# A change to a kernel

A Trainium2 kernel in raw Bass. Each change is traced through the code before it is run; then its result is given, and at the end why.

## The inputs

The reference program's inputs, by name, type and shape:

~~~text
x: float32 [16, 256, 256]
cond_256: float32 [16, 64]
cond_64: float32 [16, 64]
mask_SxS_bk1: bool [256, 256]
L0_cond_input_basis: float32 [64, 256]
L0_cond_mode_to_rank: float32 [64, 64]
L0_cond_output_basis: float32 [64, 256]
L1_cond_Wq: float32 [256, 256]
L1_cond_Wk: float32 [256, 256]
L1_cond_Wv: float32 [256, 256]
L1_cond_Wo: float32 [256, 256]
L1_cond_g1w: float32 [256, 64]
L1_cond_g1b: float32 [256]
L1_cond_b1w: float32 [256, 64]
L1_cond_b1b: float32 [256]
L1_cond_g2w: float32 [256, 64]
L1_cond_g2b: float32 [256]
L1_cond_b2w: float32 [256, 64]
L1_cond_b2b: float32 [256]
L1_cond_gate_w: float32 [1024, 256]
L1_cond_hid_w: float32 [1024, 256]
L1_cond_out_w: float32 [256, 1024]
L2_cond_Wqkv: float32 [768, 256]
L2_cond_bqkv: float32 [768]
L2_cond_Wout: float32 [256, 256]
L2_cond_bout: float32 [256]
L2_cond_Wc1: float32 [256, 320]
L2_cond_bc1: float32 [256]
L2_cond_Wc2: float32 [16, 256]
L2_cond_bc2: float32 [16]
L2_cond_We1: float32 [256, 64]
L2_cond_be1: float32 [256]
L2_cond_We2: float32 [256, 256]
L2_cond_be2: float32 [256]
L2_cond_ln_g: float32 [256]
L2_cond_ln_b: float32 [256]
L3_cond_Wq: float32 [256, 256]
L3_cond_Wk: float32 [256, 256]
L3_cond_Wv: float32 [256, 256]
L3_cond_Wo: float32 [256, 256]
L3_cond_rms_scale: float32 [256]
L3_cond_Wc: float32 [512, 64]
L3_cond_bc: float32 [512]
~~~

## The kernel

This version passes the check below. Parts that the changes do not touch are left out, as marked.

~~~python
from contextlib import ExitStack
import numpy as np
import concourse.bass as bass
from concourse import mybir
F32 = mybir.dt.float32
F32R = mybir.dt.float32r
BF16 = mybir.dt.bfloat16
ALU = mybir.AluOpType
ACT = mybir.ActivationFunctionType
AX = mybir.AxisListType.X
P = 128
NBATCH, S, D = 16, 256, 256
H, HD = 16, 16
TC, DC = S // P, D // P
C = 64
HC = C // 2
CA = C + 1
# ... lines 18 to 22 left out
PBUF = 6
MORE = 4
# ... lines 25 to 36 stand in the diff
        "smax": -13.9, "pv": (8.6, 16.5), "neg": (-5.91, 2.20), "max": (-5.61, 2.5), "xT": -26.2, "q": -24.49,
        "stack": (-23.72, -22.05, -15.9, -16.11), "k": -23.39, "v": -11.23, "tok": 18.5, "load": -30, "coh1": -11.96,
        "coh2": -10.66, "coh3": -10.31, "vsum": 1.0, "sumv": 20.5, "field": 20.98, "oT": 22.3, "wo": 26.25},
    3: {
        "smax": -13.9, "pv": (8.6, 16.5), "neg": (-5.90, 2.08), "max": (-5.6, 2.38), "xT": -26.2, "q": -24.5,
# ... lines 42 to 48 stand in the diff
BIG = -1e30
SHIFT = 96
SCORE_ROWS, SHIFTED_ROWS = SHIFT, SHIFT + 2
G1, B1, G2, B2, C1, SPEC, RANK, FIELD, SILU = 0, 2, 4, 6, 8, 10, 11, 12, 14
NV = 15
class Event:
    def __init__(self, sem, per, base=0):
        self.sem, self.per, self.base = sem, per, base
    def at(self, b, k):
        return b * self.per + (k + self.base)
    def after(self, batches):
        return Event(self.sem, self.per, self.base + batches * self.per)
class Ring:
    def __init__(self, sem, banks):
        self.sem, self.banks, self.index, self.read = sem, banks, {}, []
    def add(self, use, event, b, k):
# ... lines 65 to 68 left out
    def wait_filled(self, eng, *use):
        eng.wait_ge(self.sem, self.index[use] + 1)
        return self.bank(*use)
    def wait_free(self, pe, *use):
        u = self.index[use] - len(self.banks)
        if u >= 0:
            event, b, k = self.read[u]
            pe.wait_ge(event.sem, event.at(b, k))
        return self.bank(*use)
def plan(layer, pv):
    out = [(h, "probs", h) for h in range(H)]
    for what, at in (SLOT[layer] | {"pv": pv}).items():
        if what == "smax":
            out += [(at + h, what, h) for h in range(H)]
        elif what in ("ffn", "down"):
# ... lines 84 to 101 left out
    ring, place, before, last = list(range(PBUF)), {}, {}, {}
# ... lines 103 to 111 left out
def cond_resid_kernel(nc, ins, out):
    with ExitStack() as ctx:
        def sb(name, shape, dt=F32):
            return ctx.enter_context(nc.sbuf_tensor(name, shape, dt))
        def sem(name):
            return ctx.enter_context(nc.semaphore(name))
        banks = [ctx.enter_context(nc.psum_tensor(f"bank{i}", [P, 512], F32)) for i in range(8)]
        pv_bank, acc_bank = banks[6], banks[7]
        n_probs = PBUF * TC * S
        work = sb("work", [P, n_probs + 4 * S + HMBUF * S])
        probs = work[:, 0:n_probs + MORE * TC * S].rearrange("p (h t s) -> p h t s", h=PBUF + MORE, t=TC)
        place, before = probs_buffers()
        class Carver:
            def __init__(self, flat):
                self.flat, self.at = flat, 0
            def __call__(self, shape):
                size = int(np.prod(shape[1:]))
                piece = self.flat[0:shape[0], self.at:self.at + size]
                self.at += size
                if len(shape) == 2:
# ... lines 132 to 138 stand in the diff
        ident = sb("ident", [P, P])
        ident_bf = sb("ident_bf", [P, P], BF16)
        below = setup([HC, HC])
        ones = sb("ones", [P, P])
        raw, raw_t, raw_t2 = setup([C, C]), setup([HC, C]), setup([HC, C])
        cond_a = sb("cond_a", [CA, NBATCH])
        cond_w = setup([CA, 10, P])
        we1 = setup([CA, D])
        we2 = setup([P, DC, D])
# ... lines 148 to 154 stand in the diff
        wqkvo3 = w_hid[:, :, :].rearrange("p a (b d) -> p (a b) d", d=D).rearrange("p (m c) d -> p m c d", c=DC)
        wqkv = {1: wqkvo1, 2: wqkvo1, 3: wqkvo3}
        w_out = {1: wqkvo1[:, 3], 2: w_gate[:, :, 0:D], 3: wqkvo3[:, 3]}
        w_down = sb("w_down", [P, FC, D])
        w_c1 = sb("w_c1", [P, DC, D])
        w_c2 = sb("w_c2", [P, DC, H])
        bqk = sb("bqk", [P, 4])
# ... lines 162 to 168 stand in the diff
        half = sb("half", [P, TC])
        guard = sb("guard", [P, TC])
        xres = sb("xres", [P, NBATCH, TC, D])
        cvec = sb("cvec", [P, NV, NBATCH])
        qs = [sb(f"qs{i}", [P, H, S], F32R) for i in range(2)]
# ... lines 174 to 181 stand in the diff
        rowmax = sb("rowmax", [P, TC, H])
        negs = [sb(f"negs{u}", [P, TC, 2 * HALF], F32R) for u in range(DC)]
        nm = [sb(f"nm{u}", [2 * HALF, S], F32R) for u in range(DC)]
        rz = sb("rz", [P, TC, H])
        on = sb("on", [P, TC, D])
        ot = sb("ot", [P, DC, S])
        stat = sb("stat", [P, 3, TC])
# ... lines 189 to 206 stand in the diff
        turned = setup([HC, C])
        sgn, twice = setup([C, C]), setup([C, 1])
        mtr = sb("mtr", [P, P])
        keys_left = xn
        vsum = xn[:, 0, :]
        a1 = setup([P, DC, NBATCH])
# ... lines 213 to 230 stand in the diff
        th_ok, act1_ok, hm_ok = ev("th_ok", FC), ev("act1_ok", FC), ev("hm_ok", FC)
        c1_ok, zz_ok, ez_ok, coh_ok = ev("c1_ok", DC), ev("zz_ok", 1), ev("ez_ok", 1), ev("coh_ok", 3)
# ... lines 233 to 236 left out
        head = Ring(sem("head_full"), banks[0:2])
# ... lines 238 to 240 left out
        class Layer:
# ... lines 242 to 257 left out
            def banks_of(self, what, k):
# ... lines 259 to 264 left out
                if what == "tok":
                    return [(head, f"tok{t}", self.on, t + 1) for t in range(TC)]
                if what == "ffn":
# ... lines 268 to 274 stand in the diff
        for n in LAYERS:
            lay[n] = Layer(n, lay.get(n - 1))
        L3 = lay[3]
        for n, what, k, b in schedule("tensor"):
# ... lines 279 to 284 left out
        def rows(name, n):
            return ins[name].rearrange("(a d) -> a d", a=1).to_broadcast([n, ins[name].shape[0]])
# ... lines 287 to 296 stand in the diff
        mark = {}
        block = ctx.enter_context(nc.Block())
        @block.vector
        def _(dve):
            count = [0]
            def link(a):
                count[0] += 1
                a.then_inc(s_vch, 1)
                dve.wait_ge(s_vch, count[0])
            def eliminate(name):
                for j in range(HC - 1):
                    part = slice(j, HC + j + 1)
# ... lines 309 to 339 left out
            def once(what):
                if what == "ortho":
                    dve.wait_ge(s_q, 1)
                    dve.tensor_copy(mtr[0:C, HC:C], banks[3][0:C, 0:HC]).then_inc(s_mtr, 1)
                    dve.wait_ge(s_first_half, 1)
# ... lines 345 to 347 left out
                    dve.wait_ge(s_sign, 1)
                    link(dve.tensor_scalar(twice[:], banks[4][0:C, 0:1], 0.0, 2.0, ALU.is_ge, ALU.mult))
# ... lines 350 to 398 stand in the diff
                    dve.tensor_scalar(fs[:, 5:6], fs[:, 4:5], -1.0, None, ALU.mult).then_inc(s_top, 1)
                if what == "shares":
# ... lines 401 to 409 stand in the diff
                    if what in ONCE:
# ... lines 411 to 417 stand in the diff
                        dve.wait_ge(inv1.sem, inv1.at(b, 1))
                        for t in range(TC):
                            dve.tensor_scalar(xn[:, t, :], xres[:, b, t, :], stat[:, 2, t:t + 1], None, ALU.mult).then_inc(xn_ok.sem, 1)
                    if what in ("q", "k"):
# ... lines 422 to 429 left out
                        else:
                            part = slice(DC * side, DC * (side + 1))
# ... lines 432 to 463 left out
                    if what == "neg":
                        top = rowmax[:, :, HALF * k:HALF * (k + 1)]
# ... lines 466 to 474 left out
                    if what == "tok":
                        grids = []
                        for t in range(TC):
                            grids.append(head.wait_filled(dve, n, b, f"tok{t}")[:, :].rearrange("p (u i w) -> p u i w", u=DC, w=HW))
                            dve.reciprocal(rz[:, t, :].rearrange("p (u i) -> p u i", u=DC), grids[t][:, :, :, HD]).then_inc(L.rz.sem, 1)
                        dve.wait_ge(L.rz.sem, L.rz.at(b, TC))
                        if n == 2:
                            dve.tensor_tensor(rz[:, :, :].rearrange("p t (u i) -> p t u i", u=DC), rz[:, :, :].rearrange("p t (u i) -> p t u i", u=DC),
# ... lines 483 to 488 stand in the diff
                        for t in range(TC):
                            dve.tensor_tensor(on[:, t, :].rearrange("p (i u d) -> p u i d", u=DC, d=HD), grids[t][:, :, :, 0:HD],
# ... lines 491 to 531 left out
                    if what == "resid":
# ... lines 533 to 538 left out
                        for t in range(TC):
                            dve.scalar_tensor_tensor(y[:, t, :], acc_bank[:, t * D:(t + 1) * D], statb[:, 2, t:t + 1], mod_a[:], ALU.mult, ALU.mult).then_inc(mod_sum.sem, 1)
# ... lines 541 to 544 left out
        def _(sp):
# ... lines 546 to 555 stand in the diff
                    src = rows(name, P)
                sp.dma_start(tile[:], src).then_inc(s_ld[1], 16)
            def steps_of(n):
                L = lay[n]
                def step(what, k, b, par):
                    if what == "load" and n == 2 and b == 0:
                        sp.wait_ge(L.vp.sem, L.vp.at(0, 0))
                        sp.dma_start(wqkvo1[:, 0:3], ins["wqkvo2"][:, 0:3]).then_inc(s_ld[2], 16)
                    if what == "field" and n == 2 and b == 0:
                        sp.wait_ge(hm_ok.sem, hm_ok.at(NBATCH, 0))
                        sp.dma_start(w_out[2], ins["wqkvo2"][:, 3]).then_inc(s_ld[3], 16)
                        sp.dma_start(wqkvo3, ins["wqkvo3"]).then_inc(s_ld[3], 16)
                    if what == "load" and n == 1:
# ... lines 569 to 575 stand in the diff
                        u, side = k // 2, k % 2
                        dst, first = (qs, ks)[side][par][:, HALF * u:HALF * (u + 1), :], DC * side + u
                        done = L.stacked[u]
                        def stack(part, row):
                            sp.dma_start(dst[HD * row:HD * (row + 1)].bitcast(F32), part[:, first, :].bitcast(F32)).then_inc(done.sem, 16)
                        if not (n == 1 and b < 2):
                            sp.wait_ge(L.probs.sem, L.probs.at(b - 2, HALF * (u + 1)))
                        sp.wait_ge(L.qk_hi.sem, L.qk_hi.at(b, side + 1))
# ... lines 584 to 587 left out
                    if what == "max":
                        sp.wait_ge(L.nm.sem, L.nm.at(b, k + 1))
                        sp.dma_start(qs[par][SHIFT:SHIFT + 2, HALF * k:HALF * (k + 1), :].bitcast(F32), nm[k][:].bitcast(F32)).then_inc(L.shifted[k].sem, 16)
                    if what == "resid":
                        sp.wait_ge(L3.x_new.sem, L3.x_new.at(b, 1))
                        sp.dma_start(out[b].rearrange("(t p) d -> p t d", p=P), xres[:, b, :, :]).then_inc(stored.sem, 16)
                return step
            run_layers("sync", steps_of)
# ... lines 596 to 624 stand in the diff
                        rsqrt(b, statb, sq2, ms2, inv2)
                        pool.tensor_tensor(xres[:, b, :, :], xres[:, b, :, :], y[:], ALU.add).then_inc(xy_ok.sem, 1)
                    if what == "wo" and n == 2:
                        pool.wait_ge(attn2_ok.sem, attn2_ok.at(b, 1))
                        pool.tensor_tensor(xres[:, b, :, :], xres[:, b, :, :], y[:], ALU.add).then_inc(L.x_new.sem, 1)
# ... lines 630 to 642 left out
                def rsqrt(b, st, sq, ms, inv):
                    pool.wait_ge(sq.sem, sq.at(b, TC))
                    pool.tensor_tensor(st[:, 1, :], st[:, 0, :], guard[:], ALU.add).then_inc(ms.sem, 1)
                    pool.wait_ge(ms.sem, ms.at(b, 1))
                    pool.tensor_tensor(st[:, 2, :], st[:, 1, :], half[:], ALU.pow).then_inc(inv.sem, 1)
# ... lines 648 to 650 left out
        @block.scalar
# ... lines 652 to 676 stand in the diff
                            act.wait_ge(s_rank, 1)
                        act.activation(h_rank[:], t[:, 0:S], ACT.Identity, scale=cvec[:, RANK, b:b + 1]).then_inc(h_rank_ok.sem, 1)
                    if what == "squares" and n == 1:
                        act.wait_ge(x1_ok.sem, x1_ok.at(b, 1))
                        for t in range(TC):
                            act.activation(xn[:, t, :], xres[:, b, t, :], ACT.Square, scale=D ** -0.5, accum_out=stat[:, 0, t:t + 1]).then_inc(sq1.sem, 1)
                    if what == "xT":
                        bank = head.wait_filled(act, n, b, "xT")
                        for c in range(DC):
                            src = bank[:, c * S:(c + 1) * S]
                            if n == 1:
                                a = act.activation(xt[:, c, :], src, ACT.Identity, scale=cvec[:, G1 + c, b:b + 1],
                                                   bias=cvec[:, B1 + c, b:b + 1])
# ... lines 690 to 704 left out
                    if what == "v" and n != 2:
                        bank = head.wait_filled(act, n, b, "v")
                        act.copy(vp[par][:, :, :, 0:HD], bank[:, :].rearrange("p (t h d) -> p t h d", t=TC, h=H)).then_inc(L.vp.sem, 1)
                    if what == "coh1":
                        bank = head.wait_filled(act, n, b, "coh1")
                        for c in range(DC):
                            act.activation(c1t[:, c, :], bank[:, c * S:(c + 1) * S], ACT.Tanh,
                                           bias=cvec[:, C1 + c, b:b + 1]).then_inc(c1_ok.sem, 1)
                    if what == "coh2":
                        act.wait_ge(zz_ok.sem, zz_ok.at(b, 1))
# ... lines 715 to 722 stand in the diff
                            act.wait_ge(lay[n_was].pv.sem, lay[n_was].pv.at(b_was, k_was // HG + 1))
# ... lines 724 to 742 left out
                    if what == "yT":
                        bank = head.wait_filled(act, n, b, "yT")
                        for c in range(DC):
                            act.activation(yt[:, c, :], bank[:, c * S:(c + 1) * S], ACT.Identity, scale=cvec[:, G2 + c, b:b + 1],
                                           bias=cvec[:, B2 + c, b:b + 1]).then_inc(yt_ok.sem, 1)
# ... lines 748 to 755 left out
        def _(pe):
# ... lines 757 to 769 left out
            pe.matmul(banks[6][0:NBATCH, 0:D], ones[0:1, 0:NBATCH], be2[:], start=False, stop=True).then_inc(s_raw_field, 1)
            pe.wait_ge(s_vch, mark["inv_a"])
            pe.matmul(banks[2][0:HC, 0:HC], inv_a_t[:], cross[:], start=True, stop=True).then_inc(s_z, 1)
            pe.matmul(banks[5][0:C, 0:HC], raw_t[:], inv_a_t[:], start=True, stop=True)
            pe.wait_ge(s_vch, mark["Z"])
            pe.matmul(banks[3][0:HC, 0:HC], z[:], z[:], start=True, stop=True).then_inc(s_zz, 1)
            pe.matmul(banks[4][0:HC, 0:HC], inv_a[:], z[:], start=True, stop=True).then_inc(s_m1, 1)
# ... lines 777 to 782 stand in the diff
                    pe.wait_ge(s_vch, mark["inv_c"])
# ... lines 784 to 804 stand in the diff
                        m = pe.transpose(banks[7][:, t * NBATCH:(t + 1) * NBATCH], fld[:, 1, t * P:(t + 1) * P], ident[0:NBATCH, 0:NBATCH])
                    m.then_inc(s_fa, 1)
            def steps_of(n):
# ... lines 808 to 821 left out
                def transposes(bank, src):
                    for c in range(DC):
                        for t in range(TC):
                            m = pe.transpose(bank[:, c * S + t * P:c * S + (t + 1) * P], src[:, t, c * P:(c + 1) * P], ident[:])
                    return m
# ... lines 827 to 845 stand in the diff
                        for t in range(TC):
                            m = pe.matmul(bank[:, t * D:(t + 1) * D], h_rank[:, t * P:(t + 1) * P], w_outb[:], start=True, stop=True)
# ... lines 848 to 953 left out
                    if what == "down":
# ... lines 955 to 959 left out
                                          start=(k == 0 and t == 0), stop=(k == FC - 1 and t == TC - 1))
# ... lines 961 to 967 stand in the diff
                        pe.matmul(acc_bank[:, :], pick[:, b:b + 1].to_broadcast([P, P]), mod_parts[:], start=True, stop=True).then_inc(mod_full.sem, 1)
# ... lines 969 to 971 left out
def chunked(a):
    return np.ascontiguousarray(a.reshape(-1, P, a.shape[1]).transpose(1, 0, 2))
# ... lines 974 to 979 left out
def layouts(v):
# ... lines 981 to 990 left out
    return {
# ... lines 992 to 995 left out
        "cond_a": np.concatenate([v["cond_256"].T, np.repeat(one, NBATCH, 1)], 0), "cond_64t": v["cond_64"].T,
        "cond_w": cond_w, "we1": with_bias(v["L2_cond_We1"], v["L2_cond_be1"]), "we2": chunked(v["L2_cond_We2"].T),
# ... lines 998 to 1006 stand in the diff
        "w_gate": chunked(v["L1_cond_gate_w"].T), "w_hid": chunked(v["L1_cond_hid_w"].T), "w_down": chunked(v["L1_cond_out_w"].T),
# ... lines 1008 to 1013 left out
def kernel(**inputs):
# ... lines 1015 to 1017 left out
    arrays, ins = {}, {}
    for name, a in layouts({k: np.asarray(a) for k, a in inputs.items()}).items():
        a = np.ascontiguousarray(a)
        arrays[f"in_{name}"] = a
        ins[name] = nc.dram_tensor(f"in_{name}", a.shape, mybir.dt.from_np(a.dtype), kind="ExternalInput").ap()
# ... lines 1023 to 1026 left out
~~~

## The check

Each version is built for the chip and then run in the instruction-level simulator with its race detector on. The run must end, and the outputs must be finite and agree with the reference within bounds. A version can fail by a data race, a semaphore race, a deadlock, NaN or inf, wrong values, a read of memory that it has not written, or a refusal by the build. The simulator fills memory that was never written with NaN and refuses most reads of bytes that still belong to an earlier tile. The race detector takes semaphore waits and drains, with what follows from them, as order. Queue order serves between TensorE's matmuls and transposes, except in the row-tile case below; on another engine it does not order a compute instruction's write after an earlier compute instruction's read, whatever the distance. It also counts as data races, when nothing orders them, two engines on one PSUM bank and 32-partition quadrant, reads included; two matmuls from different row tiles of one tiling mode into one bank and quadrant; and two Pool instructions in which different Q7 cores both read or both write the same 16 partitions, the cores being counted from each operand's start partition. A wait on an engine's compute instruction covers its earlier compute instructions. Most reads of SBUF or PSUM bytes last written under another tensor's name are refused, padding included.

## Change 1, to the kernel above

~~~diff
--- before.py
+++ after.py
@@ -25,12 +25,12 @@
 HALF = H // 2
 HMBUF = 4
 LAYERS = (1, 2, 3)
-CLEARS = 21
+SMALL_CLEARS, CLEARS = 10, 24
 SLOTS = H
 SLOT = {
     1: {
         "smax": -13.9, "pv": (5.2, 9.68, 13.2, 15.81), "neg": (-6.41, 2.20), "max": (-6.11, 2.5), "xT": -27.59, "q": -24.35,
-        "stack": (-25.3, -22.4, -15.9, -15.8), "k": -22.83, "v": -12.2, "tok": 18.3, "load": -46, "spec": -34, "rank": -33,
+        "stack": (-25.3, -22.4, -15.9, -15.8), "k": -22.83, "v": -12.2, "tok": 18.3, "load": -46, "rank": -33,
         "cond": -31.47, "squares": -30.39, "xn": -29, "oT": 20.8, "wo": 22.0, "yn": 23.35, "yT": 25.44, "ffn": (25.73, 1.15),
         "down": (28.2, 1.15)},
     2: {
@@ -42,7 +42,7 @@
         "stack": (-25.1, -22.4, -15.9, -15.8), "k": -23.2, "v": -11.0, "tok": 18.48, "mod": 11.73,
         "oT": 21.22, "wo": 21.4, "squares": 21.62, "resid": 25.83},
 }
-ONCE = {"ortho": -33.5, "tables": -32.2, "mod rows": -25.5, "norm": -22.0, "turned": -20.0, "top": -18.0, "shares": -16.0, "spread": -14.5}
+ONCE = {"ortho": -33.5, "top": -30.3, "shares": -26.5, "spread": -22.0}
 LATER = {"vector": {"q": 0.5, "k": 0.5, "ffn": 0.3, "oT": 0.39, "field": -0.34}, "scalar": {"wo": 1.0, "pv": 0.3, "yn": -0.02, "oT": 0.08}, "gpsimd": {"max": -0.28}}
 FEW_PV = (4.49, 9.2, 13.2, 16.4)
 FI = 0.3 * 0.7
@@ -132,7 +132,8 @@
                     return piece
                 names = [f"d{i}" for i in range(len(shape) - 1)]
                 return piece.rearrange(f"p ({' '.join(names)}) -> p {' '.join(names)}", **dict(zip(names, shape[1:])))
-        setup, ffn = Carver(work), Carver(work)
+        yt = sb("yt", [P, DC, S])
+        setup, ffn, setup_late = Carver(work), Carver(work), Carver(yt[:, :, :].rearrange("p c s -> p (c s)"))
         ffn.at = n_probs
         ot_raw = sb("ot_raw", [P, NG, S])
         setup_more = Carver(ot_raw[:, :, :].rearrange("p g s -> p (g s)"))
@@ -148,7 +149,7 @@
         be2 = setup([1, D])
         ln_gb = setup([NBATCH, 2, D])
         pe_t = setup([P, DC, S])
-        w_basis = sb("w_basis", [P, DC, P])
+        w_basis = setup_late([P, DC, P])
         w_outb = sb("w_outb", [P, D])
         w_gate, w_hid = sb("w_gate", [P, DC, FF]), sb("w_hid", [P, DC, FF])
         wqkvo1 = sb("wqkvo1", [P, 4, DC, D])
@@ -162,7 +163,7 @@
         bv_rows, bout_rows = sb("bv_rows", [P, D]), sb("bout_rows", [P, D])
         bc2_rows = sb("bc2_rows", [P, H])
         w_mod = setup([CA, 2 * D])
-        rms_rows = sb("rms_rows", [P, D])
+        rms_rows = setup_late([P, D])
         mask_q, mask_k = (setup([P, TC * S // 4]).bitcast(mybir.dt.uint8).rearrange("p (t s) -> p t s", t=TC) for _ in range(2))
         big_q, big_k = sb("big_q", [P, TC, S], BF16), sb("big_k", [P, TC, S], BF16)
         some_key = sb("some_key", [P, TC])
@@ -174,8 +175,8 @@
         ks = [sb(f"ks{i}", [P, H, S], F32R) for i in range(2)]
         vp = [sb(f"vp{i}", [P, TC, H, HW]) for i in range(2)]
         coh = [sb(f"coh{i}", [P, TC, H]) for i in range(2)]
-        x_in, xt_in = sb("x_in", [P, TC, D]), sb("xt_in", [P, DC, S])
-        h_spec, h_rank = sb("h_spec", [P, S]), sb("h_rank", [P, S])
+        x_in, c1t = sb("x_in", [P, TC, D]), sb("c1t", [P, DC, S])
+        h_rank = sb("h_rank", [P, S])
         xn = sb("xn", [P, TC, D])
         xt = sb("xt", [P, DC, S])
         qk_hi, qk_lo = sb("qk_hi", [P, 4, S], F32R), sb("qk_lo", [P, 4, S], F32R)
@@ -189,18 +190,15 @@
         statb = sb("statb", [P, 3, TC])
         y = sb("y", [P, TC, D])
         yn = sb("yn", [P, TC, D])
-        yt = sb("yt", [P, DC, S])
         th, act1 = ffn([P, 2, S]), ffn([P, 2, S])
         hm = ffn([P, HMBUF, S])
-        c1t = xt_in
-        masked = xt_in[:, :, :].bitcast(BF16).rearrange("p a (t s) -> p a t s", t=TC)
+        masked = c1t[:, :, :].bitcast(BF16).rearrange("p a (t s) -> p a t s", t=TC)
         tick = sb("tick", [1, 2])
         zz, ez = sb("zz", [P, TC, H]), sb("ez", [P, TC, H])
         mod_parts = sb("mod_parts", [P, 2 * D], BF16)
         pick = sb("pick", [P, NBATCH], BF16)
         mod_s, mod_a = x_in[:, 0, :], x_in[:, 1, :]
-        pick_rows = setup([P, NBATCH])
-        silu3, mod_rest, mod_more = setup([CA, P]), y[:, :, :].rearrange("p t d -> p (t d)"), yn[:, 0, :].bitcast(BF16)
+        silu3, mod_rest = setup([CA, P]), y[:, :, :].rearrange("p t d -> p (t d)")
         gj, gj_row = setup_more([HC, C]), setup_more([HC, C])
         gj_c = setup([HC, 4])
         cross, z, m1_t, inv_a, inv_a_t, inv_c, inv_c_t, start_c = (setup([HC, HC]) for _ in range(8))
@@ -213,18 +211,21 @@
         fld = setup_more([NBATCH, 3, D])
         fs = setup([NBATCH, 8])
         fld_t = setup([P, DC, NBATCH])
-        th_c = setup([C, NBATCH])
+        th_c, less = setup([C, NBATCH]), setup([C, NBATCH])
+        eps = setup([NBATCH, 1])
         s_first, s_ld0, s_ld = sem("s_first"), sem("s_ld0"), {n: sem(f"s_ld{n}") for n in LAYERS}
         s_memset = sem("s_memset")
         s_vch = sem("s_vch")
         s_gram, s_cond, s_z, s_zz, s_m1, s_turned, s_q, s_sign = (sem(f"s_{a}") for a in ("gram", "cond", "z", "zz", "m1", "turned", "q", "sign"))
         s_cvec, s_tanh, s_m1_t, s_first_half, s_turned_t, s_root = (sem(f"s_{a}") for a in ("cvec", "tanh", "m1_t", "first_half", "turned_t", "root"))
         s_mtr, s_rank, s_tables, s_raw_field, s_var, s_rstd, s_fld, s_fld_t = (sem(f"s_{a}") for a in ("mtr", "rank", "tables", "raw_field", "var", "rstd", "fld", "fld_t"))
-        s_silu, s_mod = sem("s_silu"), sem("s_mod")
+        s_silu, s_silu3, s_mod, s_mod_row, s_mod_scaled, s_mod_part, s_mod_rest = (sem(f"s_{a}") for a in ("silu", "silu3", "mod", "mod_row", "mod_scaled", "mod_part", "mod_rest"))
+        s_xt = [sem(f"s_xt{g}") for g in range(NBATCH // 4)]
+        s_pick, s_spec, s_keys, s_some, s_mean, s_fld_n = (sem(f"s_{a}") for a in ("pick", "spec", "keys", "some", "mean", "fld_n"))
         s_fs, s_top, s_exp, s_shares, s_fa, s_field = (sem(f"s_{a}") for a in ("fs", "top", "exp", "shares", "fa", "field"))
         def ev(name, per):
             return Event(sem(name), per)
-        x_loaded, h_spec_ok, h_rank_ok, x1_ok = ev("x_loaded", 32), ev("h_spec_ok", 1), ev("h_rank_ok", 1), ev("x1_ok", 1)
+        x_loaded, h_spec_ok, h_rank_ok, x1_ok = ev("x_loaded", 16), ev("h_spec_ok", 1), ev("h_rank_ok", 1), ev("x1_ok", 1)
         sq1, ms1, inv1, xn_ok = ev("sq1", TC), ev("ms1", 1), ev("inv1", 1), ev("xn_ok", TC)
         y_ok, sq2, ms2, inv2 = ev("y_ok", 1), ev("sq2", TC), ev("ms2", 1), ev("inv2", 1)
         yn_ok, yt_ok, xy_ok = ev("yn_ok", TC), ev("yt_ok", DC), ev("xy_ok", 1)
@@ -268,7 +269,7 @@
                     return [(head, f"ffn{k}", hm_ok, k + 1)]
                 if what in ("q", "k"):
                     return [(head, what, self.qk_lo, "qk".index(what) + 1)]
-                reader = {"spec": (h_spec_ok, 1), "rank": (h_rank_ok, 1), "cond": (x1_ok, 1), "xT": (self.xt, DC),
+                reader = {"rank": (h_rank_ok, 1), "cond": (x1_ok, 1), "xT": (self.xt, DC),
                           "v": (self.vp, 1), "coh1": (c1_ok, DC), "coh2": (zz_ok, 1), "oT": (self.ot, DC), "yT": (yt_ok, DC)}
                 return [(head, what, *reader[what])] if what in reader else []
         lay = {}
@@ -287,10 +288,10 @@
         loads_first = [(raw, "raw"), (ident, "ident"), (below, "below")]
         loads0 = [(raw_t, "raw_t"), (raw_t2, "raw_t2"), (cond_a, "cond_a"),
                   (cond_w, "cond_w"), (we1, "we1"), (we2, "we2"), (be2, "be2"), (ln_gb, "ln_gb"), (pe_t, "pe_t"),
-                  (w_basis, "w_basis"), (w_outb, "w_outb"), (mask_q, "mask_q"), (mask_k, "mask_k"),
-                  (bqk, "bqk"), (w_mod, "w_mod"), (pick_rows, "pick")]
+                  (w_basis[:, :, 0:C], "w_basis"), (w_outb[0:C, :], "w_outb"), (mask_q, "mask_q"), (mask_k, "mask_k"),
+                  (bqk, "bqk"), (w_mod, "w_mod"), (rms_rows, "rms")]
         loads1 = [(wqkvo1, "wqkvo1"), (w_gate, "w_gate"), (w_hid, "w_hid"), (w_down, "w_down"),
-                  (w_c1, "w_c1"), (w_c2, "w_c2"), (bv_rows, "bv"), (bout_rows, "bout"), (bc2_rows, "bc2"), (rms_rows, "rms")]
+                  (w_c1, "w_c1"), (w_c2, "w_c2"), (bv_rows, "bv"), (bout_rows, "bout"), (bc2_rows, "bc2")]
         def start_layers(eng):
             eng.wait_ge(s_ld0, 16 * (len(loads0) + 2))
             eng.wait_ge(s_ld[1], 16 * len(loads1))
@@ -350,49 +351,6 @@
                     dve.wait_ge(s_ld0, 16 * (len(loads0) + 2))
                     dve.scalar_tensor_tensor(cvec[0:C, RANK, :], cvec[0:C, RANK, :], twice[:], cvec[0:C, RANK, :], ALU.mult, ALU.subtract)\
                         .then_inc(s_rank, 1)
-                if what == "tables":
-                    dve.tensor_copy(ident_bf[:], ident[:]).then_inc(s_tables, 1)
-                    dve.tensor_scalar(big_q[:], mask_q[:], BIG, None, ALU.mult).then_inc(s_tables, 1)
-                    dve.tensor_scalar(big_k[:], mask_k[:], BIG, None, ALU.mult).then_inc(s_tables, 1)
-                    link(dve.tensor_scalar(keys_left[:], mask_q[:], -1.0, 1.0, ALU.mult, ALU.add))
-                    link(dve.tensor_reduce(some_key[:], keys_left[:], AX, ALU.add))
-                    link(dve.reciprocal(statb[:, 0, :], some_key[:]))
-                    link(dve.tensor_tensor(some_key[:], some_key[:], statb[:, 0, :], ALU.mult))
-                    mark["some"] = count[0]
-                    dve.wait_ge(s_tanh, 1)
-                    dve.wait_ge(s_memset, CLEARS)
-                    link(dve.scalar_tensor_tensor(th_c[:], th_c[:], 1.0, cond_a[0:C, :], ALU.add, ALU.mult))
-                    link(dve.tensor_scalar(cvec[0:C, SILU, :], th_c[:], 0.5, None, ALU.mult))
-                    for g in range(3):
-                        a = dve.tensor_copy(silu3[:, HC * g:HC * g + NBATCH], cvec[0:CA, SILU, :])
-                    a.then_inc(s_silu, 1)
-                    dve.tensor_copy(pick[:], pick_rows[:]).then_inc(s_tables, 1)
-                    dve.wait_ge(s_raw_field, 1)
-                    link(dve.tensor_reduce(fs[:, 0:1], banks[6][0:NBATCH, 0:D], AX, ALU.add))
-                    link(dve.tensor_scalar(fs[:, 0:1], fs[:, 0:1], -1.0 / D, None, ALU.mult))
-                    link(dve.tensor_scalar(fld[:, 0, :], banks[6][0:NBATCH, 0:D], fs[:, 0:1], None, ALU.add))
-                    link(dve.tensor_tensor(fld[:, 1, :], fld[:, 0, :], fld[:, 0, :], ALU.mult))
-                    link(dve.tensor_reduce(fs[:, 1:2], fld[:, 1, :], AX, ALU.add))
-                    dve.tensor_scalar(fs[:, 2:3], fs[:, 1:2], 1.0 / D, 1e-5, ALU.mult, ALU.add).then_inc(s_var, 1)
-                if what == "mod rows":
-                    dve.wait_ge(s_mod, 1)
-                    link(dve.tensor_copy(mod_rest[:, 0:D], banks[5][:, 0:D]))
-                    dve.wait_ge(s_ld[1], 16 * len(loads1))
-                    link(dve.scalar_tensor_tensor(mod_rest[:, D:2 * D], banks[5][:, D:2 * D], 1.0, rms_rows[:], ALU.add, ALU.mult))
-                    link(dve.tensor_copy(mod_parts[:], mod_rest[:]))
-                    for g in (1, 2):
-                        link(dve.tensor_tensor(mod_rest[:], mod_rest[:], (mod_parts, mod_more)[g - 1][:], ALU.subtract))
-                        link(dve.tensor_copy(mod_more[:], mod_rest[:]))
-                        link(dve.tensor_copy(mod_parts[HC * g:HC * g + NBATCH, :], mod_more[HC * g:HC * g + NBATCH, :]))
-                    mark["mod rows"] = count[0]
-                if what == "norm":
-                    dve.wait_ge(s_rstd, 1)
-                    link(dve.tensor_scalar(fld[:, 0, :], fld[:, 0, :], fs[:, 3:4], None, ALU.mult))
-                    link(dve.tensor_tensor(fld[:, 0, :], fld[:, 0, :], ln_gb[:, 0, :], ALU.mult))
-                    dve.tensor_tensor(fld[:, 0, :], fld[:, 0, :], ln_gb[:, 1, :], ALU.add).then_inc(s_fld, 1)
-                if what == "turned":
-                    dve.wait_ge(s_fld_t, 1)
-                    dve.tensor_copy(fld_t[:], banks[7][:, 0:DC * NBATCH].rearrange("p (c b) -> p c b", c=DC)).then_inc(s_fld, 1)
                 if what == "top":
                     dve.wait_ge(s_fs, 1)
                     link(dve.tensor_reduce(fs[:, 4:5], banks[6][0:NBATCH, 0:S], AX, ALU.max))
@@ -401,9 +359,9 @@
                     dve.wait_ge(s_exp, 1)
                     link(dve.reciprocal(fs[:, 7:8], fs[:, 6:7]))
                     dve.tensor_scalar(fld[:, 1, :], fld[:, 2, :], fs[:, 7:8], FI, ALU.mult, ALU.mult).then_inc(s_shares, 1)
-                if what == "spread":
-                    dve.wait_ge(s_fa, 1)
-                    dve.tensor_copy(cvec[:, FIELD:FIELD + TC, :], banks[7][:, 0:TC * NBATCH].rearrange("p (t b) -> p t b", t=TC)).then_inc(s_field, 1)
+                    dve.wait_ge(s_keys, TC)
+                    link(dve.reciprocal(statb[:, 0, :], some_key[:]))
+                    dve.tensor_tensor(some_key[:], some_key[:], statb[:, 0, :], ALU.mult).then_inc(s_some, 1)
             def steps_of(n):
                 L = lay[n]
                 def step(what, k, b, par):
@@ -411,7 +369,7 @@
                         once(what)
                     if what == "cond":
                         bank = head.wait_filled(dve, n, b, "cond")
-                        dve.wait_ge(x_loaded.sem, x_loaded.at(b, 32))
+                        dve.wait_ge(x_loaded.sem, x_loaded.at(b, 16))
                         dve.tensor_tensor(xres[:, b, :, :], bank[:, :].rearrange("p (t d) -> p t d", t=TC), x_in[:], ALU.add)\
                             .then_inc(x1_ok.sem, 1)
                     if what == "xn":
@@ -483,6 +441,8 @@
                                               coh[par][:, :, :].rearrange("p t (i u) -> p t u i", u=DC), ALU.mult).then_inc(rz_coh.sem, 1)
                             dve.wait_ge(rz_coh.sem, rz_coh.at(b, 1))
                         if n == 3:
+                            if b == 0:
+                                dve.wait_ge(s_some, 1)
                             dve.tensor_tensor(rz[:], rz[:], some_key[:, :].rearrange("p (t a) -> p t a", a=1).to_broadcast([P, TC, H]),
                                               ALU.mult).then_inc(rz_some.sem, 1)
                             dve.wait_ge(rz_some.sem, rz_some.at(b, 1))
@@ -546,10 +506,15 @@
             for tile, name in loads_first:
                 sp.dma_start(tile[:], ins[name]).then_inc(s_first, 16)
             for tile, name in loads0:
-                sp.dma_start(tile[:], ins[name]).then_inc(s_ld0, 16)
+                src = ins[name]
+                if len(src.shape) == 1:
+                    src = rows(name, P)
+                sp.dma_start(tile[:], src).then_inc(s_ld0, 16)
             sp.wait_ge(s_memset, 5)
             sp.dma_start(cvec[0:C, SPEC, :], ins["cond_a"][0:C, :]).then_inc(s_ld0, 16)
             sp.dma_start(cvec[0:C, RANK, :], ins["cond_64t"]).then_inc(s_ld0, 16)
+            for g in range(NBATCH // 4):
+                sp.dma_start(xres[:, 4 * g:4 * (g + 1), :, :], ins["x_t"][4 * g:4 * (g + 1)].rearrange("b p c s -> p b c s")).then_inc(s_xt[g], 16)
             for tile, name in loads1:
                 src = ins[name]
                 if len(src.shape) == 1:
@@ -569,7 +534,6 @@
                         sp.wait_ge(x1_ok.sem, x1_ok.at(b, 0))
                         sp.wait_ge(s_memset, 1)
                         sp.dma_start(x_in[:], ins["x"][b].rearrange("(t p) d -> p t d", p=P)).then_inc(x_loaded.sem, 16)
-                        sp.dma_start(xt_in[:], ins["x_t"][b]).then_inc(x_loaded.sem, 16)
                     if what == "stack" and n == 1 and b == 0 and k == 0:
                         sp.wait_ge(s_memset, CLEARS)
                     if what == "stack":
@@ -596,29 +560,66 @@
             sp.wait_ge(stored.sem, 16 * NBATCH)
         @block.gpsimd
         def _(pool):
-            clears = [(half[:], -0.5), (ones[:], 1.0), (guard[:], 1e-6), (cvec[:], 0.0), (cvec[C:CA, SILU, :], 1.0)]
+            clears = [(half[:], -0.5), (ones[:], 1.0), (guard[:], 1e-6), (cvec[:], 0.0), (cvec[C:CA, SILU, :], 1.0),
+                      (w_basis[:, :, C:P], 0.0), (w_outb[C:P, :], 0.0), (mtr[:], 0.0), (silu3[:], 0.0), (eps[:], 1e-5)]
+            assert len(clears) == SMALL_CLEARS
             for i in range(2):
                 clears += [(qs[i][32:64, :, :].bitcast(F32), 0.0), (qs[i][64:96, :, :].bitcast(F32), 0.0),
                            (ks[i][32:64, :, :].bitcast(F32), 0.0), (ks[i][64:96, :, :].bitcast(F32), 0.0),
                            (ks[i][96:98, :, :].bitcast(F32), 1.0), (vp[i][:, :, :, HD:HW], 0.0), (vp[i][:, :, :, HD:HD + 1], 1.0)]
-            clears += [(mtr[:], 0.0), (silu3[:], 0.0)]
+            assert len(clears) == CLEARS
+            def clear(first, end):
+                for k in range(first, end):
+                    if k:
+                        pool.wait_ge(s_memset, k)
+                    pool.memset(*clears[k]).then_inc(s_memset, 1)
             def root(name):
                 pool.wait_ge(s_vch, mark[name])
                 pool.tensor_tensor(gj_c[:, 3:4], gj_c[:, 2:3], half[0:HC, 0:1], ALU.pow).then_inc(s_root, 1)
-            assert len(clears) == CLEARS
-            for k, (tile, value) in enumerate(clears):
-                if k:
-                    pool.wait_ge(s_memset, k)
-                if k == CLEARS - 5:
-                    root("A")
-                pool.memset(tile, value).then_inc(s_memset, 1)
+            clear(0, 15)
+            pool.wait_ge(s_memset, 15)
+            pool.wait_ge(s_tanh, 3)
+            pool.tensor_tensor(cvec[0:C, SILU, :], th_c[:], less[:], ALU.mult).then_inc(s_silu, 1)
+            pool.wait_ge(s_silu, 1)
+            clear(15, 18)
+            pool.wait_ge(s_memset, 18)
+            pool.wait_ge(s_first, 16 * len(loads_first))
+            for g in range(P // HC):
+                column = HC * g % (P - HC)
+                pool.tensor_copy(pick[HC * g:HC * (g + 1), :], ident[HC * g:HC * (g + 1), column:column + NBATCH]).then_inc(s_pick, 1)
+                pool.wait_ge(s_pick, g + 1)
+            clear(18, 19)
+            pool.wait_ge(s_memset, 19)
+            pool.wait_ge(s_var, 1)
+            pool.tensor_tensor(fs[:, 2:3], fs[:, 1:2], eps[:], ALU.add).then_inc(s_var, 1)
+            pool.wait_ge(s_var, 2)
+            pool.tensor_tensor(fs[:, 3:4], fs[:, 2:3], half[0:NBATCH, 0:1], ALU.pow).then_inc(s_rstd, 1)
+            pool.wait_ge(s_rstd, 1)
+            root("A")
+            pool.wait_ge(s_root, 1)
+            pool.wait_ge(s_fld_n, 1)
+            pool.tensor_tensor(fld[:, 1, :], fld[:, 1, :], ln_gb[:, 0, :], ALU.mult).then_inc(s_fld_n, 1)
+            pool.wait_ge(s_fld_n, 2)
+            pool.tensor_tensor(fld[:, 1, :], fld[:, 1, :], ln_gb[:, 1, :], ALU.add).then_inc(s_fld, 1)
+            pool.wait_ge(s_fld, 1)
+            pool.wait_ge(s_mod_row, 2)
+            pool.tensor_tensor(mod_rest[:, D:2 * D], mod_rest[:, D:2 * D], rms_rows[:], ALU.mult).then_inc(s_mod_scaled, 1)
+            pool.wait_ge(s_mod_scaled, 1)
+            pool.tensor_tensor(mod_rest[:, D:2 * D], mod_rest[:, D:2 * D], rms_rows[:], ALU.add).then_inc(s_mod_scaled, 1)
+            pool.wait_ge(s_mod_scaled, 2)
+            pool.wait_ge(s_mod_part, 1)
+            pool.tensor_tensor(mod_rest[:], mod_rest[:], mod_parts[:], ALU.subtract).then_inc(s_mod_rest, 1)
+            pool.wait_ge(s_mod_rest, 1)
+            clear(19, CLEARS)
+            pool.wait_ge(s_memset, CLEARS)
+            pool.wait_ge(s_mod_part, 3)
+            pool.tensor_tensor(mod_rest[2 * HC:3 * HC, :], mod_rest[2 * HC:3 * HC, :], mod_parts[2 * HC:3 * HC, :], ALU.subtract).then_inc(s_mod_rest, 1)
+            pool.wait_ge(s_mod_rest, 2)
             root("C")
+            pool.wait_ge(s_root, 2)
             def steps_of(n):
                 L = lay[n]
                 def step(what, k, b, par):
-                    if what == "norm":
-                        pool.wait_ge(s_var, 1)
-                        pool.tensor_tensor(fs[:, 3:4], fs[:, 2:3], half[0:NBATCH, 0:1], ALU.pow).then_inc(s_rstd, 1)
                     if what == "squares" and n == 1:
                         rsqrt(b, stat, sq1, ms1, inv1)
                     if what == "yn":
@@ -652,25 +653,67 @@
         def _(act):
             act.wait_ge(s_ld0, 16 * (len(loads0) + 2))
             act.activation(th_c[:], cond_a[0:C, :], ACT.Tanh, scale=0.5).then_inc(s_tanh, 1)
+            act.activation(less[:], cond_a[0:C, :], ACT.Copy, scale=-1.0).then_inc(s_tanh, 1)
             act.wait_ge(s_memset, 5)
+            act.wait_ge(s_tanh, 2)
+            act.activation(th_c[:], th_c[:], ACT.Identity, scale=-0.5, bias=half[0:C, 0:1]).then_inc(s_tanh, 1)
             act.wait_ge(s_cond, 1)
             act.copy(cvec[:, 0:10, :], banks[4][:, 0:10 * NBATCH].rearrange("p (v b) -> p v b", v=10)).then_inc(s_cvec, 1)
             act.activation(a1[:], banks[5][:, 0:DC * NBATCH].rearrange("p (c b) -> p c b", c=DC), ACT.Relu).then_inc(s_cvec, 1)
+            act.copy(ident_bf[:], ident[:]).then_inc(s_tables, 1)
+            act.activation(big_q[:], mask_q[:], ACT.Copy, scale=BIG).then_inc(s_tables, 1)
+            act.activation(big_k[:], mask_k[:], ACT.Copy, scale=BIG).then_inc(s_tables, 1)
+            for t in range(TC):
+                act.activation(keys_left[:, t, :], mask_q[:, t, :], ACT.Identity, scale=-1.0, bias=ones[:, 0:1],
+                               accum_out=some_key[:, t:t + 1]).then_inc(s_keys, 1)
+            act.wait_ge(s_raw_field, 1)
+            act.activation(fld[:, 0, :], banks[6][0:NBATCH, 0:D], ACT.Copy, accum_out=fs[:, 0:1]).then_inc(s_mean, 1)
+            act.wait_ge(s_mean, 1)
+            act.activation(fs[:, 0:1], fs[:, 0:1], ACT.Copy, scale=-1.0 / D).then_inc(s_mean, 1)
+            act.wait_ge(s_mean, 2)
+            act.activation(fld[:, 0, :], banks[6][0:NBATCH, 0:D], ACT.Identity, bias=fs[:, 0:1]).then_inc(s_mean, 1)
+            act.wait_ge(s_mean, 3)
+            act.activation(fld[:, 1, :], fld[:, 0, :], ACT.Square, scale=D ** -0.5, accum_out=fs[:, 1:2]).then_inc(s_var, 1)
+            act.wait_ge(s_silu, 1)
+            act.wait_ge(s_memset, SMALL_CLEARS)
+            for g in range(3):
+                act.copy(silu3[:, HC * g:HC * g + NBATCH], cvec[0:CA, SILU, :]).then_inc(s_silu3, 1)
             act.wait_ge(s_m1, 1)
             act.activation(m1_t[:], banks[4][0:HC, 0:HC], ACT.Copy, scale=-1.0).then_inc(s_m1_t, 1)
-            act.wait_ge(s_memset, CLEARS)
             act.copy(mtr[0:C, 0:HC], banks[5][0:C, 0:HC]).then_inc(s_first_half, 1)
             act.wait_ge(s_turned, 1)
             act.copy(turned[:], banks[2][0:HC, 0:C]).then_inc(s_turned_t, 1)
+            act.wait_ge(s_rstd, 1)
+            act.activation(fld[:, 1, :], fld[:, 0, :], ACT.Copy, scale=fs[:, 3:4]).then_inc(s_fld_n, 1)
+            act.wait_ge(s_mod, 1)
+            for half_row in range(2):
+                part = slice(D * half_row, D * (half_row + 1))
+                act.copy(mod_rest[:, part], banks[5][:, part]).then_inc(s_mod_row, 1)
+            for b in range(NBATCH):
+                act.wait_ge(s_spec, b + 1)
+                act.activation(xres[:, b, 0, :], banks[b % 2][:, 0:S], ACT.Identity, scale=cvec[:, SPEC, b:b + 1]).then_inc(h_spec_ok.sem, 1)
+                if b == 4:
+                    act.wait_ge(s_mod_scaled, 2)
+                    act.copy(mod_parts[:], mod_rest[:]).then_inc(s_mod_part, 1)
+                if b == 5:
+                    act.wait_ge(s_fld_t, 1)
+                    act.copy(fld_t[:], banks[7][:, 0:DC * NBATCH].rearrange("p (c b) -> p c b", c=DC)).then_inc(s_fld, 1)
+                if b == 9:
+                    act.wait_ge(s_mod_rest, 1)
+                    for g in (1, 2):
+                        rows_g = slice(HC * g, HC * (g + 1))
+                        act.copy(mod_parts[rows_g, :], mod_rest[rows_g, :]).then_inc(s_mod_part, 1)
+            act.wait_ge(s_mod_rest, 2)
+            act.copy(mod_parts[2 * HC:3 * HC, :], mod_rest[2 * HC:3 * HC, :]).then_inc(s_mod_part, 1)
             def steps_of(n):
                 L = lay[n]
                 def step(what, k, b, par):
+                    if what == "spread":
+                        act.wait_ge(s_fa, 1)
+                        act.copy(cvec[:, FIELD:FIELD + TC, :], banks[7][:, 0:TC * NBATCH].rearrange("p (t b) -> p t b", t=TC)).then_inc(s_field, 1)
                     if what == "top":
                         act.wait_ge(s_top, 1)
                         act.activation(fld[:, 2, :], banks[6][0:NBATCH, 0:S], ACT.Exp, bias=fs[:, 5:6], accum_out=fs[:, 6:7]).then_inc(s_exp, 1)
-                    if what == "spec":
-                        t = head.wait_filled(act, n, b, "spec")
-                        act.activation(h_spec[:], t[:, 0:S], ACT.Identity, scale=cvec[:, SPEC, b:b + 1]).then_inc(h_spec_ok.sem, 1)
                     if what == "rank":
                         t = head.wait_filled(act, n, b, "rank")
                         if b == 0:
@@ -715,8 +758,6 @@
                         act.wait_ge(coh_ok.sem, coh_ok.at(b, 0))
                         act.activation(ez[:], zz[:], ACT.Exp, scale=-1.0).then_inc(ez_ok.sem, 1)
                     if what == "probs":
-                        if n == 1 and b == 0 and k == 0:
-                            act.wait_ge(s_field, 1)
                         bank = back.wait_filled(act, n, b, f"p{k}")
                         if before[n, b, k]:
                             n_was, b_was, k_was = before[n, b, k]
@@ -777,6 +818,28 @@
             pe.wait_ge(s_m1_t, 1)
             pe.matmul(banks[2][0:HC, 0:C], m1_t[:], raw_t[:], start=True, stop=False)
             pe.matmul(banks[2][0:HC, 0:C], ident[0:HC, 0:HC], raw_t2[:], start=False, stop=True).then_inc(s_turned, 1)
+            pe.wait_ge(s_silu3, 3)
+            pe.wait_ge(s_first_half, 1)
+            pe.matmul(banks[5][:, :], silu3[:], w_mod[:], start=True, stop=True).then_inc(s_mod, 1)
+            pe.wait_ge(s_memset, SMALL_CLEARS)
+            for b in range(NBATCH):
+                if b % 4 == 0:
+                    pe.wait_ge(s_xt[b // 4], 16)
+                if b >= 2:
+                    pe.wait_ge(h_spec_ok.sem, b - 1)
+                for c in range(DC):
+                    m = pe.matmul(banks[b % 2][:, 0:S], w_basis[:, c, :], xres[:, b, c, :], start=(c == 0), stop=(c == DC - 1))
+                m.then_inc(s_spec, 1)
+                if b == 3:
+                    pe.wait_ge(s_fld, 1)
+                    for c in range(DC):
+                        m = pe.transpose(banks[7][:, c * NBATCH:(c + 1) * NBATCH], fld[:, 1, c * P:(c + 1) * P], ident[0:NBATCH, 0:NBATCH])
+                    m.then_inc(s_fld_t, 1)
+                if b == 7:
+                    pe.wait_ge(s_fld, 2)
+                    for c in range(DC):
+                        m = pe.matmul(banks[6][0:NBATCH, 0:S], fld_t[:, c, :], pe_t[:, c, :], start=(c == 0), stop=(c == DC - 1))
+                    m.then_inc(s_fs, 1)
             def once(what):
                 if what == "ortho":
                     pe.wait_ge(s_turned_t, 1)
@@ -784,21 +847,6 @@
                     pe.matmul(banks[3][0:C, 0:HC], turned[:], inv_c_t[:], start=True, stop=True).then_inc(s_q, 1)
                     pe.wait_ge(s_vch, mark["Q"])
                     pe.matmul(banks[4][0:C, 0:1], sgn[:], ones[0:C, 0:1], start=True, stop=True).then_inc(s_sign, 1)
-                if what == "mod rows":
-                    pe.wait_ge(s_silu, 1)
-                    pe.wait_ge(s_memset, CLEARS)
-                    pe.wait_ge(s_first_half, 1)
-                    pe.matmul(banks[5][:, :], silu3[:], w_mod[:], start=True, stop=True).then_inc(s_mod, 1)
-                if what == "norm":
-                    pe.wait_ge(s_fld, 1)
-                    for c in range(DC):
-                        m = pe.transpose(banks[7][:, c * NBATCH:(c + 1) * NBATCH], fld[:, 0, c * P:(c + 1) * P], ident[0:NBATCH, 0:NBATCH])
-                    m.then_inc(s_fld_t, 1)
-                if what == "turned":
-                    pe.wait_ge(s_fld, 2)
-                    for c in range(DC):
-                        m = pe.matmul(banks[6][0:NBATCH, 0:S], fld_t[:, c, :], pe_t[:, c, :], start=(c == 0), stop=(c == DC - 1))
-                    m.then_inc(s_fs, 1)
                 if what == "shares":
                     pe.wait_ge(s_shares, 1)
                     for t in range(TC):
@@ -827,19 +875,13 @@
                 def step(what, k, b, par):
                     if what in ONCE:
                         once(what)
-                    if what == "spec":
-                        pe.wait_ge(x_loaded.sem, x_loaded.at(b, 32))
-                        bank = head.wait_free(pe, n, b, "spec")
-                        for c in range(DC):
-                            m = pe.matmul(bank[:, 0:S], w_basis[:, c, :], xt_in[:, c, :], start=(c == 0), stop=(c == DC - 1))
-                        m.then_inc(head.sem, 1)
                     if what == "rank":
-                        pe.wait_ge(h_spec_ok.sem, h_spec_ok.at(b, 1))
                         if b == 0:
+                            pe.wait_ge(h_spec_ok.sem, h_spec_ok.at(NBATCH, 0))
                             pe.wait_ge(s_mtr, 1)
                             pe.wait_ge(s_first_half, 1)
                         bank = head.wait_free(pe, n, b, "rank")
-                        pe.matmul(bank[:, 0:S], mtr[:], h_spec[:], start=True, stop=True).then_inc(head.sem, 1)
+                        pe.matmul(bank[:, 0:S], mtr[:], xres[:, b, 0, :], start=True, stop=True).then_inc(head.sem, 1)
                     if what == "cond":
                         pe.wait_ge(h_rank_ok.sem, h_rank_ok.at(b, 1))
                         bank = head.wait_free(pe, n, b, "cond")
@@ -961,7 +1003,8 @@
                         m.then_inc(down_part.sem, 1)
                     if what == "mod":
                         if b == 0:
-                            pe.wait_ge(s_vch, mark["mod rows"])
+                            pe.wait_ge(s_mod_part, 4)
+                            pe.wait_ge(s_pick, P // HC)
                             pe.wait_ge(attn2_ok.sem, attn2_ok.at(NBATCH, 0))
                         else:
                             pe.wait_ge(mod_sum.sem, mod_sum.at(b - 1, 2))
@@ -998,9 +1041,7 @@
         "be2": v["L2_cond_be2"][None, :],
         "ln_gb": np.broadcast_to(np.stack([v["L2_cond_ln_g"], v["L2_cond_ln_b"]])[None], (NBATCH, 2, D)),
         "pe_t": chunked(position_table().T),
-        "pick": np.concatenate([np.eye(P // 4, NBATCH, dtype=np.float32)] * 3 + [np.zeros((P // 4, NBATCH), np.float32)], 0),
-        "w_basis": chunked(np.pad(v["L0_cond_input_basis"].T, ((0, 0), (0, P - C)))),
-        "w_outb": np.pad(v["L0_cond_output_basis"], ((0, P - C), (0, 0))),
+        "w_basis": chunked(v["L0_cond_input_basis"].T), "w_outb": v["L0_cond_output_basis"],
         "mask_q": chunked(mask), "mask_k": chunked(mask.T),
         "bqk": np.concatenate([by_dim(b2[0]).reshape(DC, P), by_dim(b2[1]).reshape(DC, P)]).T,
         "wqkvo1": qkvo(v["L1_cond_Wq"], v["L1_cond_Wk"], v["L1_cond_Wv"], v["L1_cond_Wo"]),
~~~

### Trace

1. Hunks in order. CLEARS goes from 21 to 24, with SMALL_CLEARS 10. SLOT loses "spec"; ONCE keeps ortho, top, shares, spread. `yt` is created early and carved into `w_basis` and `rms_rows`. `c1t` replaces `xt_in`, and `h_spec` goes. `mod_more` and `pick_rows` go; `less`, `eps` and many semaphores come. `x_loaded` drops to 16 per batch. The load lists change, with rms moved to loads0. DVE loses tables, mod rows, norm and turned; spread moves to ACT. SP loads `x_t` into `xres`. Pool gets a long serial preamble. ACT and PE get the setup work plus a 16-trip spec loop on banks 0 and 1. The "mod" wait changes, and the host layout drops its padding.

2. Clears. Five old entries plus five new give 10; two times seven more give 24, so both asserts hold. The first five keep their indices, so `sp.wait_ge(s_memset, 5)` still covers cvec. `clear(0,15)`, `(15,18)`, `(18,19)` and `(19,CLEARS)` cover 0..23 once, and each waits for its predecessor. Pool also waits for its own last instruction before each different one (`s_memset`, `s_silu`, `s_pick`, `s_var`, `s_rstd`, `s_root`, `s_fld_n`, `s_fld`, `s_mod_scaled`, `s_mod_rest`), so clashes of Q7 cores over partitions are ordered.

3. Carving. `w_basis` takes 256 floats and `rms_rows` 256; `yt` has 2*256 = 512, an exact fit under the one name yt. Setup in `work`: 32+192+1280+256+512+256+512+512+512+256+128+4+256+64+64+1+32+8+32+16+16+1 = 4942 floats. `work` holds 3072+1024+1024 = 5120, so it fits. Standalone SBUF shrinks.

4. Can `w_basis` be read unwritten? Columns 0:C come from DMA in loads0 and C:P from memset 5; PE has `pe.wait_ge(s_memset, SMALL_CLEARS)`. The s_ld0 wait follows from ACT, whose `act.wait_ge(s_ld0, ...)` precedes the `s_silu3` that PE awaits. `w_outb` is the same: rows 0:C by DMA, the rest memset 6. `rms_rows` is read by Pool after `s_tanh` 3, which follows ACT's s_ld0 wait. `yt` is overwritten at yT only after ACT saw `s_spec` 16 and `s_mod_rest` 2, so both readers are finished.

5. The spec loop. b=0 waits `s_xt[0]` at 16 and writes bank 0; ACT waits s_spec 1 and writes `xres[:, 0, 0, :]`. b=2 waits h_spec_ok 1, so bank 0 has been read. b=15 waits 14, meaning trip 13 on bank 1 is done. In-place writing of chunk 0 comes after both chunk matmuls, since `m.then_inc(s_spec, 1)` is on the second. Rank for b=0 waits h_spec_ok.at(16,0)=16, which also frees both head banks before the ring's first use. "cond" overwrites `xres[:, b]` on DVE after the head fill, which PE issues behind h_rank_ok and hence behind rank's read. Rows 64..127 are zero times zero scale, hence finite.

6. Do the interleaved waits cycle?
 - Pool waits s_tanh 3 (ACT, needs s_ld0 and memset 5), then s_var 1 (ACT after s_raw_field, which PE issues before its inv_a wait), then root A. No cycle yet.
 - ACT waits s_m1, which needs root A: available. It then gives s_m1_t, s_first_half, s_turned_t, s_fld_n. Pool raises s_fld to 1, PE's b=3 passes and transposes.
 - PE's mod matmul needs silu3 3 and first_half 1, both given; ACT copies both halves; Pool scales. ACT at b=4 waits mod_scaled 2, at b=5 s_fld_t, raising s_fld to 2. PE at b=7 waits exactly 2, and trips 4..7 need h_spec_ok of at most 6, reached before.
 - ACT b=9 waits mod_rest 1, Pool follows mod_part 1. mod_part reaches 3, Pool subtracts, mod_rest 2, ACT ends with mod_part 4. Root C follows; only ortho, after the PE loop, needs inv_c. No cycle in printed lines.

7. Same-engine hazards on ACT. `th_c` in place has `act.wait_ge(s_tanh, 2)`; `fs[:, 0:1]` and `fld[:, 0, :]` have s_mean 1, 2, 3. The write of `fld[:, 1, :]` after Square is behind s_rstd, which Pool gives after s_var. `mod_parts` rewritten at b=9 is behind s_mod_rest 1, which follows s_mod_part 1.

8. Values. Silu: (-0.5*tanh-0.5)*(-c) = 0.5c(1+tanh), right. Variance: Square with scale D**-0.5 sums to the variance, plus 1e-5, pow -0.5. Second mod half: x*rms+rms = (1+x)*rms. The split: group 0 holds the high part, group 1 the first remainder, group 2 the second after the subtraction on rows 64:96. Pick: columns 0, 32, 64, 0 for g=0..3; g=3 reads ident rows 96..127 at columns 0..15, all zero, as the old table had.

9. Does the dropped `act.wait_ge(s_field, 1)` leave ACT writing probs over setup too early? The spread copy waits s_fa, so PE's and DVE's setup reads are past. As for ACT's own write, batch 1 squares come at -30.39+16 = -14.39, after spread at -22, and ACT's xT of batch 1 at -11.59 waits a fill that follows those squares through Pool, DVE and PE. That wait covers the spread copy before probs at 0.

10. Banks. Bank 5 is read by ACT before its h_spec increments, which PE awaits to 16. Bank 6: PE's b=7 write follows s_fld 2, past ACT's reads. Bank 7: the shares transposes follow s_shares, past ACT's fld_t copy. PE writes it as `acc_bank` after probs, past spread.

11. Operands. Pool touches no PSUM in the added lines. ACT's PSUM reads start at whole words. `ident_bf` is copied from `ident`, which belongs to s_first; ACT's s_cond wait follows PE's opening, whose s_first wait is not printed. `some_key` is read at layer 3 behind s_some; `s_keys` at TC covers both accumulations. Hidden waits on `s_tables` (now at most 3) and hidden uses of `mark["some"]` are not printed.

12. Weighing: no printed line leaves a pair unordered, a count short or a byte unwritten. The riskiest new access is ACT's in-place write of `xres[:, b, 0, :]`, closed by `act.wait_ge(s_spec, b + 1)`. What remains is the unprinted setup lines: a fourth s_tables count would deadlock, a stale mark would stop the build. The forecast is a pass.

Verdict before the run: it passes the check (chance of passing: 76 in 100).

### Result

The version passed the check.

## Why change 1 passed

A near version failed with a semaphore race:

~~~text
SemaphoreRace: PE (I-11520) waits for semaphore $136 s_xt >= 16, which can be met by SP (I-5557) (incremented it to 16) and also by SP (I-5572) (incremented it to 256): on hardware the wait may pass after either.
~~~

From that version to this one:

~~~diff
--- before.py
+++ after.py
@@ -221,5 +221,6 @@
         s_mtr, s_rank, s_tables, s_raw_field, s_var, s_rstd, s_fld, s_fld_t = (sem(f"s_{a}") for a in ("mtr", "rank", "tables", "raw_field", "var", "rstd", "fld", "fld_t"))
         s_silu, s_silu3, s_mod, s_mod_row, s_mod_scaled, s_mod_part, s_mod_rest = (sem(f"s_{a}") for a in ("silu", "silu3", "mod", "mod_row", "mod_scaled", "mod_part", "mod_rest"))
-        s_xt, s_spec, s_keys, s_some, s_mean, s_fld_n = (sem(f"s_{a}") for a in ("xt", "spec", "keys", "some", "mean", "fld_n"))
+        s_xt = [sem(f"s_xt{g}") for g in range(NBATCH // 4)]
+        s_pick, s_spec, s_keys, s_some, s_mean, s_fld_n = (sem(f"s_{a}") for a in ("pick", "spec", "keys", "some", "mean", "fld_n"))
         s_fs, s_top, s_exp, s_shares, s_fa, s_field = (sem(f"s_{a}") for a in ("fs", "top", "exp", "shares", "fa", "field"))
         def ev(name, per):
@@ -513,6 +514,6 @@
             sp.dma_start(cvec[0:C, SPEC, :], ins["cond_a"][0:C, :]).then_inc(s_ld0, 16)
             sp.dma_start(cvec[0:C, RANK, :], ins["cond_64t"]).then_inc(s_ld0, 16)
-            for b in range(NBATCH):
-                sp.dma_start(xres[:, b, :, :], ins["x_t"][b]).then_inc(s_xt, 16)
+            for g in range(NBATCH // 4):
+                sp.dma_start(xres[:, 4 * g:4 * (g + 1), :, :], ins["x_t"][4 * g:4 * (g + 1)].rearrange("b p c s -> p b c s")).then_inc(s_xt[g], 16)
             for tile, name in loads1:
                 src = ins[name]
@@ -577,31 +578,44 @@
                 pool.tensor_tensor(gj_c[:, 3:4], gj_c[:, 2:3], half[0:HC, 0:1], ALU.pow).then_inc(s_root, 1)
             clear(0, 15)
+            pool.wait_ge(s_memset, 15)
             pool.wait_ge(s_tanh, 3)
             pool.tensor_tensor(cvec[0:C, SILU, :], th_c[:], less[:], ALU.mult).then_inc(s_silu, 1)
+            pool.wait_ge(s_silu, 1)
             clear(15, 18)
+            pool.wait_ge(s_memset, 18)
             pool.wait_ge(s_first, 16 * len(loads_first))
             for g in range(P // HC):
                 column = HC * g % (P - HC)
-                pool.tensor_copy(pick[HC * g:HC * (g + 1), :], ident[HC * g:HC * (g + 1), column:column + NBATCH]).then_inc(s_tables, 1)
+                pool.tensor_copy(pick[HC * g:HC * (g + 1), :], ident[HC * g:HC * (g + 1), column:column + NBATCH]).then_inc(s_pick, 1)
+                pool.wait_ge(s_pick, g + 1)
             clear(18, 19)
+            pool.wait_ge(s_memset, 19)
             pool.wait_ge(s_var, 1)
             pool.tensor_tensor(fs[:, 2:3], fs[:, 1:2], eps[:], ALU.add).then_inc(s_var, 1)
             pool.wait_ge(s_var, 2)
             pool.tensor_tensor(fs[:, 3:4], fs[:, 2:3], half[0:NBATCH, 0:1], ALU.pow).then_inc(s_rstd, 1)
+            pool.wait_ge(s_rstd, 1)
             root("A")
+            pool.wait_ge(s_root, 1)
             pool.wait_ge(s_fld_n, 1)
             pool.tensor_tensor(fld[:, 1, :], fld[:, 1, :], ln_gb[:, 0, :], ALU.mult).then_inc(s_fld_n, 1)
             pool.wait_ge(s_fld_n, 2)
             pool.tensor_tensor(fld[:, 1, :], fld[:, 1, :], ln_gb[:, 1, :], ALU.add).then_inc(s_fld, 1)
+            pool.wait_ge(s_fld, 1)
             pool.wait_ge(s_mod_row, 2)
             pool.tensor_tensor(mod_rest[:, D:2 * D], mod_rest[:, D:2 * D], rms_rows[:], ALU.mult).then_inc(s_mod_scaled, 1)
             pool.wait_ge(s_mod_scaled, 1)
             pool.tensor_tensor(mod_rest[:, D:2 * D], mod_rest[:, D:2 * D], rms_rows[:], ALU.add).then_inc(s_mod_scaled, 1)
+            pool.wait_ge(s_mod_scaled, 2)
             pool.wait_ge(s_mod_part, 1)
             pool.tensor_tensor(mod_rest[:], mod_rest[:], mod_parts[:], ALU.subtract).then_inc(s_mod_rest, 1)
+            pool.wait_ge(s_mod_rest, 1)
             clear(19, CLEARS)
+            pool.wait_ge(s_memset, CLEARS)
             pool.wait_ge(s_mod_part, 3)
             pool.tensor_tensor(mod_rest[2 * HC:3 * HC, :], mod_rest[2 * HC:3 * HC, :], mod_parts[2 * HC:3 * HC, :], ALU.subtract).then_inc(s_mod_rest, 1)
+            pool.wait_ge(s_mod_rest, 2)
             root("C")
+            pool.wait_ge(s_root, 2)
             def steps_of(n):
                 L = lay[n]
@@ -810,5 +824,6 @@
             pe.wait_ge(s_memset, SMALL_CLEARS)
             for b in range(NBATCH):
-                pe.wait_ge(s_xt, 16 * (b + 1))
+                if b % 4 == 0:
+                    pe.wait_ge(s_xt[b // 4], 16)
                 if b >= 2:
                     pe.wait_ge(h_spec_ok.sem, b - 1)
@@ -990,5 +1005,5 @@
                         if b == 0:
                             pe.wait_ge(s_mod_part, 4)
-                            pe.wait_ge(s_tables, 3 + P // HC)
+                            pe.wait_ge(s_pick, P // HC)
                             pe.wait_ge(attn2_ok.sem, attn2_ok.at(NBATCH, 0))
                         else:
~~~

The place most easily broken is the load of `x_t` into `xres`, which PE reads in the spec loop. The near version put all sixteen loads on one semaphore and waited `pe.wait_ge(s_xt, 16 * (b + 1))`. Its message says the wait for 16 can be met by the DMA that brought `s_xt` to 16 and also by the one that brought it to 256. The completions of those DMAs have no order among themselves, so a count of 16 does not say which batch landed. The Trainium skill's DMA page states the same: in-flight DMAs sharing a semaphore can fill each other's count, and each in-flight slot needs its own.

This version gives each group of four batches its own semaphore, `s_xt = [sem(f"s_xt{g}") for g in range(NBATCH // 4)]`, with one DMA each, and PE waits `pe.wait_ge(s_xt[b // 4], 16)` at b = 0, 4, 8 and 12. Sixteen is then the whole count, and only one DMA can supply it.

The version pair also moves Pool's `pick` copies from `s_tables` to `s_pick`, since ACT increments `s_tables` too, and adds a wait on Pool's own last increment after the Pool steps that lacked one. The printed message names only `s_xt`; what those other edits prevent is not run separately.

On a chip. No chip run of this version is shown, and a pass in the simulator leaves that open.

The trace in hindsight. The forecast was right, but the deciding point was only half argued. Step 5 says "b=0 waits `s_xt[0]` at 16" and never says why one DMA per semaphore matters. Step 2 covers the Pool waits, the other part of the repair.

Step 3's sum holds: its terms match the printed `setup` pieces and come to 4942, under the 5120 of `work`.

Step 9's order through batch 1's squares and step 11's `s_first` and `s_tables` doubts rest on left-out lines; the pass settles them for the simulator.

To carry over. When a change adds several DMAs in flight and a consumer that waits for them one by one, check that each waited count is the full total of its own semaphore, or that every increment it does not count is ordered after the wait or after the increments it counts.
